# A change to a kernel

A Trainium2 kernel in Tile for eight cores. Each change is traced through the code before it is run; then its result is given, and at the end why.

## The inputs

From the reference program:

~~~python
kernel_name = 'mk_prb_d1_jaxref_r8_a50ee6'
~~~

The reference program's inputs, by name, type and shape, before any split over the cores:

~~~text
L0_attn_x: bfloat16 [4, 512, 128]
L0_attn_ln1_g: bfloat16 [128]
L0_attn_ln1_b: bfloat16 [128]
L0_attn_ln2_g: bfloat16 [128]
L0_attn_ln2_b: bfloat16 [128]
L0_attn_W_qkv: bfloat16 [128, 384]
L0_attn_W_O: bfloat16 [128, 128]
L0_attn_b_O: bfloat16 [128]
L0_attn_W_ug: bfloat16 [128, 256]
L0_attn_b_ug: bfloat16 [256]
L0_attn_B_w: bfloat16 [128, 128]
L0_attn_A: bfloat16 [128]
L0_attn_C_w: bfloat16 [128, 128]
L0_attn_mlp_W1: bfloat16 [128, 512]
L0_attn_mlp_b1: bfloat16 [512]
L0_attn_mlp_W2: bfloat16 [512, 128]
L0_attn_mlp_b2: bfloat16 [128]
L0_ffn_router_ln_w: bfloat16 [128]
L0_ffn_router_ln_b: bfloat16 [128]
L0_ffn_router_w: bfloat16 [128, 8]
L0_ffn_router_b: bfloat16 [8]
L0_ffn_exp_ln_w: bfloat16 [8, 128]
L0_ffn_exp_ln_b: bfloat16 [8, 128]
L0_ffn_w1: bfloat16 [8, 128, 512]
L0_ffn_b1: bfloat16 [8, 512]
L0_ffn_w2: bfloat16 [8, 512, 128]
L0_ffn_b2: bfloat16 [8, 128]
L0_ffn_out_ln_w: bfloat16 [128]
L0_ffn_out_ln_b: bfloat16 [128]
~~~

## The kernel

This version passes the check below.

~~~python
import numpy as np
import ml_dtypes
import concourse.bass as bass
from concourse import mybir
from concourse.libnrt import CoreAddress, get_dma_mask_from_physical, logical_to_physical_core_id
A = mybir.ActivationFunctionType
ALU = mybir.AluOpType
AX = mybir.AxisListType
BF = mybir.dt.bfloat16
F32 = mybir.dt.float32
U32 = mybir.dt.uint32
ET = mybir.EngineType
EPS = 1e-5
NEG = -1.0e30
def input_shard_spec():
    return {"L0_attn_x": (("core_a", "core_b"), None, None)}
def _tables():
    c = np.arange(128)
    ident = np.concatenate([np.eye(128), -np.eye(128)], axis=1).astype(np.float32)
    qsel = (c[:, None] % 32 == (c[None, :] // 64) * 16 + c[None, :] % 16).astype(np.float32)
    hmask = ((c[:, None] // 8) % 4 == np.arange(4)[None, :]).astype(np.float32)
    iota = np.tile(np.arange(8, dtype=np.float32)[None, :], (128, 1))
    cst = np.concatenate([qsel, hmask, iota], axis=1)
    q = c[:, None] % 32
    kk = np.arange(64)[None, :]
    band = (kk > q) & (kk <= q + 32)
    m = np.where(band, 0.0, NEG).astype(np.float32)
    m0 = np.where(band & (kk >= 32), 0.0, NEG).astype(np.float32)
    dyn = np.zeros((2, 128, 514), np.float32)
    for h in range(2):
        for b in range(8):
            dyn[h, :, b * 64:(b + 1) * 64] = m0 if (h == 0 and b == 0) else m
        dyn[h, :, 512] = float(h)
    bf = ml_dtypes.bfloat16
    return ident.astype(bf), cst.astype(bf), dyn.astype(bf)
def kernel(tc, ins, outs):
    nc = tc.nc
    I = {k.replace("L0_", ""): v for k, v in ins.items()}
    out = outs[0]
    id_np, cst_np, dyn_np = _tables()
    id_d = nc.inline_tensor(id_np, name="id_tab")
    cst_d = nc.inline_tensor(cst_np, name="cst_tab")
    dyn_d = nc.inline_tensor(dyn_np, name="dyn_tab")
    PE, ACT, DVE, POOL, SP = nc.tensor, nc.scalar, nc.vector, nc.gpsimd, nc.sync
    with tc.sbuf_pool(name="sb", bufs=1) as sb, tc.psum_pool(name="ps", bufs=1) as ps, \
            tc.manual_schedule(engines={ET.PE, ET.Activation, ET.DVE, ET.Pool, ET.SP}):
        def T(shape, dt, name):
            return sb.tile(shape, dt, name=name)
        def bank(i, shape, dt, name):
            return ps.tile(list(shape), dt, tag=f"b{i}", bufs=1, name=name)
        def vrow(k):
            return I[k].rearrange("(a d) -> a d", a=1)
        pid = SP.partition_id()
        half = pid % 2
        x0 = I["attn_x"][0]
        x_t = T([128, 4, 128], BF, "x_t")
        id2 = T([128, 256], BF, "id2")
        ident, nident = id2[:, 0:128], id2[:, 128:256]
        rows1 = T([128, 128], BF, "rows1")
        rowsB = T([128, 128], BF, "rowsB")
        rowsC = T([128, 128], BF, "rowsC")
        b1r = T([128, 512], BF, "b1r")
        epst = T([128, 6], F32, "epst")
        mx = [T([128, 8], BF, f"mx{g}") for g in range(4)]
        wide = T([128, 512], BF, "wide")
        cst = T([128, 140], BF, "cst")
        DVE.memset(wide[:], 0.0)
        DVE.memset(rows1[:], 0.0)
        DVE.memset(rowsB[:], 0.0)
        DVE.memset(epst[:, 0:1], EPS)
        DVE.memset(epst[:, 1:2], EPS * EPS)
        DVE.memset(epst[:, 2:4], -0.5)
        DVE.memset(epst[:, 4:5], float(np.log(2.0)))
        DVE.memset(rowsC[:], 0.0)
        POOL.memset(b1r[:], 0.0)
        b2t = T([128, 128], BF, "b2t")
        gateb = T([128, 2, 128], BF, "gateb")
        DVE.memset(b2t[:], 0.0)
        every = T([128, 8, 256], BF, "every")
        va = T([128, 4, 16, 2, 9], BF, "va")
        DVE.memset(va[:], 0.0)
        DVE.memset(va[0:64, :, :, 0, 8], 1.0)
        DVE.memset(va[64:128, :, :, 1, 8], 1.0)
        RB = dict(rlw=0, rlb=1, A=2, b_ug=3, ew=5, eb=13)
        RC = dict(ln2_g=0, ln2_b=1, b_O=2, mb2=3, rb=4)
        ACT.dma_start(out=x_t[:, 0:2, :], in_=x0[0:256, :].rearrange("(p a) d -> p a d", a=2))
        ACT.dma_start(out=id2[:], in_=id_d[:, :])
        ACT.dma_start(out=rows1[0:1, :], in_=vrow("attn_ln1_g"))
        ACT.preload_act_table_set("natural_log_exp_and_others")
        SP.dma_start(out=x_t[:, 2:4, :], in_=x0[bass.ds(half * 256, 256), :].rearrange("(p a) d -> p a d", a=2))
        SP.dma_start(out=rows1[1:2, :], in_=vrow("attn_ln1_b"))
        wqkv = T([128, 384], BF, "wqkv")
        SP.dma_start(out=wqkv[:], in_=I["attn_W_qkv"][:, :])
        SP.dma_start(out=cst[:], in_=cst_d[:, :])
        dyn = T([128, 514], BF, "dyn")
        SP.dma_start(out=dyn[:], in_=dyn_d[bass.ds(half, 1), :, :].rearrange("a p f -> p (a f)"))
        POOL.dma_start(out=rowsB[0:1, :], in_=vrow("ffn_router_ln_w"))
        POOL.dma_start(out=rowsB[1:2, :], in_=vrow("ffn_router_ln_b"))
        POOL.dma_start(out=rowsB[5:13, :], in_=I["ffn_exp_ln_w"][:, :])
        POOL.dma_start(out=rowsB[13:21, :], in_=I["ffn_exp_ln_b"][:, :])
        POOL.dma_start(out=rowsB[2:3, :], in_=vrow("attn_A"))
        POOL.dma_start(out=rowsB[3:5, :], in_=I["attn_b_ug"].rearrange("(a d) -> a d", d=128))
        wug = T([128, 256], BF, "wug")
        SP.dma_start(out=wug[:], in_=I["attn_W_ug"][:, :])
        bw = T([128, 128], BF, "bw")
        SP.dma_start(out=bw[:], in_=I["attn_B_w"][:, :])
        rw_b = T([128, 8], BF, "rw_b")
        SP.dma_start(out=rw_b[:], in_=I["ffn_router_w"][:, :])
        SP.dma_start(out=b1r[0:8, :], in_=I["ffn_b1"][:, :])
        SP.dma_start(out=b1r[8:9, :], in_=vrow("attn_mlp_b1"))
        w1 = T([128, 8, 512], BF, "w1")
        w2 = T([128, 8, 4, 128], BF, "w2")
        w1v = I["ffn_w1"].rearrange("e h i -> h e i")
        w2v = I["ffn_w2"].rearrange("e (p c) h -> p e c h", c=4)
        def ldw1(e):
            SP.dma_start(out=w1[:, e:e + 2, :], in_=w1v[:, e:e + 2, :])
        def ldw2(e):
            SP.dma_start(out=w2[:, e:e + 2], in_=w2v[:, e:e + 2])
        ldw1(0)
        SP.dma_start(out=rowsC[4:5, 0:8], in_=vrow("ffn_router_b"))
        wo = T([128, 128], BF, "wo")
        SP.dma_start(out=wo[:], in_=I["attn_W_O"][:, :])
        cwc = T([128, 2, 128], BF, "cwc")
        SP.dma_start(out=cwc[:, 0, :], in_=I["attn_C_w"][:, :])
        SP.dma_start(out=rowsC[2:3, :], in_=vrow("attn_b_O"))
        ldw1(2)
        SP.dma_start(out=rowsC[0:1, :], in_=vrow("attn_ln2_g"))
        SP.dma_start(out=rowsC[1:2, :], in_=vrow("attn_ln2_b"))
        ldw2(0)
        SP.dma_start(out=b2t[0:8, :], in_=I["ffn_b2"][:, :])
        ldw1(4)
        mw1 = T([128, 512], BF, "mw1")
        SP.dma_start(out=mw1[:], in_=I["attn_mlp_W1"][:, :])
        ldw2(2)
        mw2 = T([128, 4, 128], BF, "mw2")
        SP.dma_start(out=mw2[:], in_=I["attn_mlp_W2"].rearrange("(p c) h -> p c h", c=4))
        ldw1(6)
        ldw2(4)
        ldw2(6)
        owb = T([128, 3, 128], BF, "owb")
        SP.dma_start(out=owb[:, 2, :], in_=vrow("attn_mlp_b2").to_broadcast([128, 128]))
        SP.dma_start(out=owb[:, 0, :], in_=vrow("ffn_out_ln_w").to_broadcast([128, 128]))
        SP.dma_start(out=owb[:, 1, :], in_=vrow("ffn_out_ln_b").to_broadcast([128, 128]))
        SP.dma_start(out=every[:].rearrange("p r d -> p (r d)"), in_=I["ffn_w2"][0:4].rearrange("e (p c) h -> (e p) (c h)", c=16))
        st = T([128, 4, 6], F32, "st")
        mv = T([128, 4, 2], F32, "mv")
        rA = T([128, 2], F32, "rA")
        rA2 = [T([128, 1], F32, f"rA2_{t}") for t in range(2)]
        r1 = T([128, 2], F32, "r1")
        xhf = T([128, 2, 128], F32, "xhf")
        xhb = T([128, 2, 128], BF, "xhb")
        identf = T([128, 128], F32, "identf")
        POOL.tensor_copy(identf[:], ident)
        cf = T([128, 12], F32, "cf")
        hmask, iota = cf[:, 0:4], cf[:, 4:12]
        qsel = cst[:, 0:128]
        wdr = T([128, 128], BF, "wdr")
        rwf = T([128, 8], F32, "rwf")
        flag = T([128, 1], F32, "flag")
        def stats(h):
            for t in (2 * h, 2 * h + 1):
                DVE.bn_stats(st[:, t, :], x_t[:, t, :])
            for t in (2 * h, 2 * h + 1):
                DVE.bn_aggr(mv[:, t, :], st[:, t, :])
            if h:
                lnv = [T([128, 1], F32, f"lnv{t}") for t in range(2)]
                for t in range(2):
                    ACT.activation(lnv[t][:], mv[:, 2 + t, 1:2], A.Ln, scale=1.0 + EPS, bias=epst[:, 1:2])
                for t in range(2):
                    ACT.activation(rA2[t][:], lnv[t][:], A.Exp, scale=-0.5)
            else:
                lnv = T([128, 2], F32, "lnvp")
                ACT.activation(lnv[:], mv[:, 0:2, 1], A.Ln, scale=1.0 + EPS, bias=epst[:, 1:2])
                ACT.activation(rA[:], lnv[:], A.Exp, scale=-0.5)
        stats(0)
        stats(1)
        Sg = [bank(g, (128, 512), F32, f"S{g}") for g in range(4)]
        for _ in range(8):
            PE.matmul(Sg[3][:], wide[:, 0:128], wide[:], start=True, stop=True)
        colp = bank(4, (128, 128), BF, "colp")
        PE.transpose(colp[:], rows1[:], ident)
        cols1 = T([128, 2], F32, "cols1")
        xTp = bank(5, (128, 2, 128), BF, "xTp")
        for t in (1, 0):
            DVE.tensor_scalar(xhb[:, t, :], x_t[:, t, :], mv[:, t, 0:1], rA[:, t:t + 1], op0=ALU.subtract, op1=ALU.mult)
            PE.transpose(xTp[:, t, :], xhb[:, t, :], ident)
        DVE.tensor_copy(cols1[:], colp[:, 0:2])
        xa = T([128, 512], BF, "xa")
        nat = lambda ap: ap.rearrange("p (q a) -> p a q", a=2)
        ACT.activation(nat(xa[:, 0:256]), xTp[:], A.Identity, scale=cols1[:, 0:1], bias=cols1[:, 1:2])
        colBp = bank(4, (128, 128), BF, "colBp")
        xho = T([128, 2, 128], BF, "xho")
        xTb = [bank(i, (128, 128), BF, f"xTb{i}") for i in (7, 6)]
        for t in range(2):
            DVE.tensor_scalar(xho[:, t, :], x_t[:, 2 + t, :], mv[:, 2 + t, 0:1], rA2[t][:], op0=ALU.subtract, op1=ALU.mult)
        POOL.tensor_scalar(xhf[:, 0, :], x_t[:, 2, :], mv[:, 2, 0:1], rA2[0][:], op0=ALU.subtract, op1=ALU.mult)
        POOL.tensor_copy(cf[:], cst[:, 128:140])
        POOL.tensor_scalar(xhf[:, 1, :], x_t[:, 3, :], mv[:, 3, 0:1], rA2[1][:], op0=ALU.subtract, op1=ALU.mult)
        PE.transpose(xTb[0][:], xho[:, 0, :], ident)
        PE.transpose(xTb[1][:], xho[:, 1, :], ident)
        for _ in range(2):
            PE.matmul(Sg[3][:], wide[:, 0:128], wide[:], start=True, stop=True)
        PE.transpose(colBp[:], rowsB[:], ident)
        DVE.tensor_scalar(nat(xa[:, 256:512])[:, 1, :], xTb[1][:], cols1[:, 0:1], cols1[:, 1:2], op0=ALU.mult, op1=ALU.add)
        ACT.activation(nat(xa[:, 256:512])[:, 0, :], xTb[0][:], A.Identity, scale=cols1[:, 0:1], bias=cols1[:, 1:2])
        cols = T([128, 21], F32, "cols")
        DVE.tensor_copy(cols[:], colBp[:, 0:21])
        lnv1 = T([128, 2], F32, "lnv1")
        ACT.activation(lnv1[:], mv[:, 2:4, 1], A.Ln, scale=1.0, bias=epst[:, 0:1])
        ACT.activation(r1[:], lnv1[:], A.Exp, scale=-0.5, bias=epst[:, 4:5])
        xhT = T([128, 256], BF, "xhT")
        POOL.tensor_tensor(wdr[:], bw[:], wug[:, 0:128], op=ALU.add)
        POOL.tensor_copy(flag[:], dyn[:, 512:513])
        POOL.tensor_copy(rwf[:], rw_b[:])
        def dummy(t, n):
            o = t[:].rearrange("p a b -> p (a b)") if len(t.shape) == 3 else t[:]
            for _ in range(n):
                PE.matmul(o, wide[:, 0:128], wide[:], start=True, stop=True)
        def col(name, j=0):
            return cols[:, RB[name] + j:RB[name] + j + 1]
        ib = lambda r: ident[:, r:r + 1].to_broadcast([128, 128])
        qps = [bank(i, (128, 8, 16), F32, f"qp{i}") for i in (7, 6)]
        for i in range(2):
            PE.matmul(qps[i][:].rearrange("p b q -> p (b q)"), wqkv[:, 0:128], xa[:, 256 + 128 * i:384 + 128 * i], start=True, stop=True)
        kp = bank(5, (128, 288), F32, "kp")
        PE.matmul(kp[:], wqkv[:, 128:256], xa[:, 224:512], start=True, stop=True)
        xn2 = T([128, 2, 128], BF, "xn2")
        def xn2_op(t):
            POOL.tensor_scalar(xn2[:, t, :], x_t[:, 2 + t, :], mv[:, 2 + t, 0:1], r1[:, t:t + 1], op0=ALU.subtract, op1=ALU.mult)
        qeA = T([128, 8, 4, 16], BF, "qeA")
        qeB = T([128, 8, 4, 16], BF, "qeB")
        kT = T([128, 288], BF, "kT")
        for h4 in range(4):
            ACT.mul(qeA[:, :, h4, :], qps[0][:], hmask[:, h4:h4 + 1])
        DVE.tensor_tensor(qeB[:], qps[1][:].unsqueeze(2).to_broadcast([128, 8, 4, 16]), hmask.unsqueeze(1).unsqueeze(3).to_broadcast([128, 8, 4, 16]), op=ALU.mult)
        DVE.tensor_copy(kT[:], kp[:])
        def qe(gs, b):
            t = qeA if b < 4 else qeB
            return t[gs, 2 * (b % 4):2 * (b % 4) + 2]
        shq = lambda ap: ap.rearrange("p (s h q) -> p s h q", s=2, h=4)
        dynw = dyn[:, 0:512].rearrange("p (b k) -> p b k", k=64)
        for g in range(4):
            gs = slice(32 * g, 32 * g + 32)
            for s in range(2):
                PE.matmul(Sg[g][64 * s:64 * s + 64, 0:384].rearrange("p (b k) -> p b k", k=48), qsel[gs, 64 * s:64 * s + 64], dynw[gs, :, 16 * s:16 * s + 48], start=True, stop=False, tile_position=(32 * g, 64 * s))
        xTo = bank(4, (128, 2, 128), F32, "xTo")
        for t in range(2):
            PE.transpose(xTo[:, t, :], xhf[:, t, :], identf[:])
        dummy(Sg[3], 0)
        for b in range(8):
            for g in range(4):
                gs = slice(32 * g, 32 * g + 32)
                for s in range(2):
                    PE.matmul(Sg[g][64 * s:64 * s + 64, b * 48:(b + 1) * 48], qe(gs, b)[:, s].rearrange("p h q -> p (h q)"), kT[gs, b * 32 + 16 * s:b * 32 + 16 * s + 48], start=False, stop=(b == 7), tile_position=(32 * g, 64 * s))
        xh32 = T([128, 256], F32, "xh32")
        ACT.copy(xh32[:], xTo[:].rearrange("p a q -> p (a q)"))
        ACT.copy(xhT[:], xh32[:])
        xr = T([128, 256], F32, "xr")
        ACT.activation(xr[:], xh32[:], A.Identity, scale=col("rlw"), bias=col("rlb"))
        def va_copy(i, copy):
            rs = slice(64 * i, 64 * i + 64)
            copy(va[rs, :, :, i, 0:8], vp[rs, :, :].rearrange("p b (h d) -> p b h d", d=8))
        xes, hes = {}, {}
        def prep(e):
            xe = sb.tile([128, 256], BF, tag="xe", bufs=8, name=f"xe{e}")
            POOL.tensor_scalar(xe[:], xhT[:], col("ew", e), col("eb", e), op0=ALU.mult, op1=ALU.add)
            hes[e] = sb.tile([128, 4, 256], BF, tag="he", bufs=8, name=f"he{e}")
            xes[e] = xe
        pT = T([128, 4, 4, 128], BF, "pT")
        ST = {}
        def st_blk(gbs):
            for g, i in gbs:
                ST[g] = bank(i, (128, 4, 128), F32, f"ST{g}")
            for b in range(8):
                for g, i in gbs:
                    gs = slice(32 * g, 32 * g + 32)
                    c0 = (b % 2) * 64
                    o = ST[g][c0:c0 + 64, b // 2, :].rearrange("p (h s q) -> p s h q", s=2, h=4)
                    PE.matmul(o, kT[gs, b * 32:b * 32 + 64], qe(gs, b), start=(b < 2), stop=False, tile_position=(32 * g, c0))
                    PE.matmul(o, dyn[gs, b * 64:b * 64 + 64], shq(qsel[gs, :]), start=False, stop=False, tile_position=(32 * g, c0))
        def reduce(g):
            DVE.tensor_reduce(mx[g][:], Sg[g][:, 0:384].rearrange("p (b k) -> p b k", k=48), axis=AX.X, op=ALU.max)
        def submax(g):
            for b in range(8):
                c0 = (b % 2) * 64
                PE.matmul(ST[g][c0:c0 + 64, b // 2, :].rearrange("p (h s q) -> p s h q", s=2, h=4), mx[g][:, b:b + 1].to_broadcast([128, 64]), shq(nident), start=False, stop=(b >= 6), tile_position=(0, c0))
        def ex(g):
            ACT.activation(pT[:, g, :, :], ST[g][:], A.Exp, scale=float(8 ** -0.5))
        st_blk([(0, 7), (1, 6), (2, 5), (3, 4)])
        reduce(0)
        prep(0)
        POOL.tensor_scalar(cwc[:, 1, :], cwc[:, 0, :], -1.0, None, op0=ALU.mult)
        for e in range(1, 8):
            prep(e)
            if e in (2, 3):
                xn2_op(e - 2)
        POOL.memset(gateb[:], 0.0)
        submax(0)
        ex(0)
        vp = bank(0, (128, 4, 128), F32, "vp")
        for b in range(8):
            c0 = (b % 2) * 64
            PE.matmul(vp[c0:c0 + 64, b // 2, :], xa[:, 224 + 32 * b:288 + 32 * b], wqkv[:, 256:384], start=True, stop=True, tile_position=(0, c0))
        va_copy(0, ACT.copy)
        reduce(1)
        submax(1)
        ex(1)
        dp = bank(1, (128, 512), F32, "dp")
        PE.matmul(dp[:], rowsB[:], ident[:, RB["b_ug"]:RB["b_ug"] + 1].to_broadcast([128, 512]), start=True, stop=False)
        PE.matmul(dp[:], wdr[:], xa[:], start=False, stop=True)
        reduce(2)
        submax(2)
        ex(2)
        reduce(3)
        va_copy(1, DVE.tensor_copy)
        submax(3)
        ex(3)
        ACT.preload_act_table_set("gelu_and_others")
        sT0 = T([128, 256], F32, "sT0")
        s0 = T([128, 1], F32, "s0")
        sT = T([128, 256], BF, "sT")
        DVE.tensor_tensor_scan(sT0[:], col("A").to_broadcast([128, 256]), dp[:, 0:256], 0.0, op0=ALU.mult, op1=ALU.add)
        DVE.tensor_scalar(s0[:], sT0[:, 255:256], flag[:], None, op0=ALU.mult)
        DVE.tensor_tensor_scan(sT[:], col("A").to_broadcast([128, 256]), dp[:, 256:512], s0[:], op0=ALU.mult, op1=ALU.add)
        gp = bank(3, (128, 2, 128), F32, "gp")
        for t in range(2):
            PE.matmul(gp[:, t, :], xa[:, 256 + t:512:2], wug[:, 128:256], start=True, stop=False)
            PE.matmul(gp[:, t, :], ib(RB["b_ug"] + 1), rowsB[:], start=False, stop=True)
        pk = bank(2, (128, 56), F32, "pk")
        pks = T([128, 56], F32, "pks")
        b1c = pks[:, 0:36].rearrange("p (c e) -> p c e", e=9)
        colC = pks[:, 36:38]
        lg = pks[:, 40:56].rearrange("p (t e) -> p t e", e=8)
        for c in range(4):
            PE.matmul(pk[:, 9 * c:9 * c + 9], b1r[:, c::4], ident[:, 0:9], start=True, stop=True)
        PE.matmul(pk[:, 36:38], rowsC[:], ident[:, 0:2], start=True, stop=True)
        PE.matmul(pk[:, 38:40], rowsC[:], ident[:, 0:2], start=True, stop=True)
        PE.matmul(pk[:, 40:56].rearrange("p (t e) -> p t e", e=8), ib(RC["rb"]), rowsC[:, 0:8].unsqueeze(1).to_broadcast([128, 2, 8]), start=True, stop=False)
        for t in range(2):
            PE.matmul(pk[:, 40 + 8 * t:48 + 8 * t], xr[:, t * 128:(t + 1) * 128], rwf[:], start=False, stop=(t == 1))
        DVE.tensor_copy(pks[:], pk[:])
        hps, hcyc, ncyc = {}, (7, 5, 3), [0]
        mode = {(0, 0): "P", (4, 0): "P", (8, 0): "P", (5, 1): "D", (6, 1): "D"}
        def hbank(name):
            ncyc[0] += 1
            return bank(hcyc[(ncyc[0] - 1) % 3], (128, 2, 256), F32, name)
        def up_pe(e, j):
            hp = hbank("hp")
            m = mode.get((e, j), "A")
            for c in range(2):
                cc = 2 * j + c
                if m == "P":
                    PE.matmul(hp[:, c, :], b1r[:, cc::4], ident[:, e:e + 1].to_broadcast([128, 256]), start=True, stop=False)
                lhs, rhs = (mw1[:, cc::4], hT[:]) if e == 8 else (w1[:, e, cc::4], xes[e][:])
                PE.matmul(hp[:, c, :], lhs, rhs, start=(m != "P"), stop=True)
            if m == "D":
                hq = sb.tile([128, 2, 256], F32, tag="hq", bufs=3, name="hq")
                DVE.tensor_tensor(hq[:], hp[:], b1c[:, 2 * j:2 * j + 2, e].unsqueeze(2).to_broadcast([128, 2, 256]), op=ALU.add)
                hp = hq
            hps[e, j] = hp
        def up_act(e, j):
            hp = hps[e, j]
            if mode.get((e, j), "A") == "A":
                for c in range(2):
                    cc = 2 * j + c
                    ACT.activation(hes[e][:, cc, :], hp[:, c, :], A.Gelu, bias=b1c[:, cc, e:e + 1])
            else:
                ACT.activation(hes[e][:, 2 * j:2 * j + 2, :], hp[:], A.Gelu)
        def up(e, j):
            up_pe(e, j)
            up_act(e, j)
        up_pe(0, 0)
        up_act(0, 0)
        m8 = T([128, 2, 8], F32, "m8")
        i8 = T([128, 2, 8], U32, "i8")
        for t in range(2):
            DVE.max(m8[:, t, :], lg[:, t, :])
        for u in range(2):
            DVE.max_index(i8[:, u, :], m8[:, u, :], lg[:, u, :])
        ov = bank(6, (128, 16, 2, 9), F32, "ov")
        def pv(g):
            for h4 in range(4):
                for p in range(4):
                    h = 4 * g + h4
                    PE.matmul(ov[32 * p:32 * p + 32, h], pT[:, g, p, h4 * 32:h4 * 32 + 32], va[:, p, h], start=True, stop=True, tile_position=(0, 32 * p))
        for g in range(4):
            pv(g)
        rec = T([128, 16, 2], F32, "rec")
        DVE.reciprocal(rec[:], ov[:, :, :, 8])
        dm = T([128, 2], F32, "dm")
        DVE.tensor_tensor(dm[:], m8[:, :, 0], m8[:, :, 1], op=ALU.subtract)
        idf = T([128, 2, 2], F32, "idf")
        DVE.tensor_copy(idf[:], i8[:, :, 0:2])
        th = T([128, 2, 128], F32, "th")
        tg = T([128, 2], F32, "tg")
        ACT.activation(th[:], gp[:], A.Tanh, scale=0.5)
        ACT.activation(tg[:], dm[:], A.Tanh, scale=0.5)
        up(0, 1)
        pm = [bank(2 * t, (128, 2, 128), F32, f"pm{t}") for t in range(2)]
        def pm_y(t):
            PE.matmul(pm[t][:].rearrange("p a d -> p (a d)"), sT[:, t::2], cwc[:].rearrange("p a d -> p (a d)"), start=True, stop=False)
            PE.matmul(pm[t][:], ib(RC["b_O"]), rowsC[:].unsqueeze(1).to_broadcast([128, 2, 128]), start=False, stop=False)
            PE.matmul(pm[t][:, 0, :], ident, xn2[:, t, :], start=False, stop=False)
        pm_y(0)
        up(1, 0)
        gw = T([128, 2, 2], F32, "gw")
        oh = T([128, 2, 2, 8], F32, "oh")
        gate = T([128, 2, 8], F32, "gate")
        ob = T([128, 2, 128], BF, "ob")
        oT = T([128, 256], BF, "oT")
        oTp = bank(4, (128, 256), BF, "oTp")
        for t in range(2):
            DVE.tensor_tensor(ob[:, t, :].rearrange("p (h d) -> p h d", d=8), ov[:, :, t, 0:8], rec[:, :, t].unsqueeze(2).to_broadcast([128, 16, 8]), op=ALU.mult)
            PE.transpose(oTp[:, t * 128:(t + 1) * 128], ob[:, t, :], ident)
        DVE.tensor_copy(oT[:].rearrange("p (c b q) -> p b c q", b=2, q=32), oTp[:].rearrange("p (b c q) -> p b c q", b=2, q=32))
        DVE.tensor_tensor(oh[:], iota.unsqueeze(1).unsqueeze(1).to_broadcast([128, 2, 2, 8]), idf[:].unsqueeze(3).to_broadcast([128, 2, 2, 8]), op=ALU.is_equal)
        DVE.tensor_scalar(gw[:, :, 0], tg[:], 0.5, 0.5, op0=ALU.mult, op1=ALU.add)
        DVE.tensor_scalar(gw[:, :, 1], tg[:], -0.5, 0.5, op0=ALU.mult, op1=ALU.add)
        DVE.tensor_tensor(oh[:], oh[:], gw[:].unsqueeze(3).to_broadcast([128, 2, 2, 8]), op=ALU.mult)
        pm_y(1)
        DVE.tensor_tensor(gate[:], oh[:, :, 0, :], oh[:, :, 1, :], op=ALU.add)
        POOL.tensor_copy(gateb[:, :, 0:8], gate[:])
        up(1, 1)
        for t in range(2):
            PE.matmul(pm[t][:], oT[:, t::2], wo[:].unsqueeze(1).to_broadcast([128, 2, 128]), start=False, stop=True)
        up(2, 0)
        x1 = T([128, 2, 128], F32, "x1")
        st2 = T([128, 2, 6], F32, "st2")
        mv2 = T([128, 2, 2], F32, "mv2")
        rr2 = T([128, 2], F32, "rr2")
        for t in range(2):
            DVE.tensor_tensor(x1[:, t, :], pm[t][:, 1, :], th[:, t, :], op=ALU.mult)
        for t in range(2):
            DVE.tensor_tensor(x1[:, t, :], pm[t][:, 0, :], x1[:, t, :], op=ALU.add)
        for t in range(2):
            DVE.bn_stats(st2[:, t, :], x1[:, t, :])
        for t in range(2):
            DVE.bn_aggr(mv2[:, t, :], st2[:, t, :])
        DVE.tensor_scalar(rr2[:], mv2[:, :, 1], 4.0 * EPS, None, op0=ALU.add)
        POOL.tensor_tensor(rr2[:], rr2[:], epst[:, 2:4], op=ALU.pow)
        acc = T([128, 2, 128], F32, "acc")
        def eos(e):
            return [bank(i, (128, 128), F32, f"eo{t}") for t, i in enumerate(((6, 1), (0, 2))[e % 2])]
        def down_mm(eo, e, t, c):
            PE.matmul(eo[t][:], hes[e][:, c, t * 128:(t + 1) * 128], w2[:, e, c, :], start=(c == 0), stop=(c == 3))
        def accum(eo, e, t):
            if e == 0:
                DVE.tensor_scalar(acc[:, t, :], eo[t][:], gate[:, t, e:e + 1], None, op0=ALU.mult)
            else:
                DVE.scalar_tensor_tensor(acc[:, t, :], eo[t][:], gate[:, t, e:e + 1], acc[:, t, :], op0=ALU.mult, op1=ALU.add)
        def down_pe(e):
            eo = eos(e)
            for t in range(2):
                for c in range(4):
                    down_mm(eo, e, t, c)
            return eo
        def down_dve(eo, e):
            for t in range(2):
                accum(eo, e, t)
        def down(e):
            down_dve(down_pe(e), e)
        down(0)
        up(2, 1)
        gTp = bank(4, (128, 256), BF, "gTp")
        for t in range(2):
            PE.transpose(gTp[:, t * 128:(t + 1) * 128], gateb[:, t, :], ident)
        gT = T([128, 256], BF, "gT")
        DVE.tensor_copy(gT[:], gTp[:])
        hb = T([128, 2, 128], BF, "hb")
        for t in range(2):
            DVE.tensor_scalar(hb[:, t, :], x1[:, t, :], mv2[:, t, 0:1], rr2[:, t:t + 1], op0=ALU.subtract, op1=ALU.mult)
        up(3, 0)
        eo1 = down_pe(1)
        accum(eo1, 1, 0)
        up(3, 1)
        up(4, 0)
        eo = down_pe(2)
        up(4, 1)
        accum(eo1, 1, 1)
        down_dve(eo, 2)
        hTp = bank(4, (128, 256), BF, "hTp")
        for t in range(2):
            PE.transpose(hTp[:, t * 128:(t + 1) * 128], hb[:, t, :], ident)
        hT = T([128, 256], BF, "hT")
        DVE.tensor_scalar(hT[:], hTp[:], colC[:, 0:1], colC[:, 1:2], op0=ALU.mult, op1=ALU.add)
        up(5, 0)
        eo = eos(3)
        for c in range(4):
            down_mm(eo, 3, 0, c)
        up(5, 1)
        for c in range(4):
            down_mm(eo, 3, 1, c)
        down_dve(eo, 3)
        mh = T([128, 4, 256], BF, "mh")
        hes[8] = mh
        bp = bank(4, (128, 2, 128), F32, "bp")
        for t in range(2):
            PE.matmul(bp[:, t, :], gT[:, t * 128:(t + 1) * 128], b2t[:], start=True, stop=True)
        up(8, 0)
        down(4)
        DVE.tensor_tensor(acc[:], acc[:], bp[:], op=ALU.add)
        up(8, 1)
        xx1 = T([128, 2, 128], F32, "xx1")
        s3 = T([128, 2, 128], F32, "s3")
        xob = T([128, 2, 128], F32, "xob")
        obf = owb[:, 1, :].unsqueeze(1).to_broadcast([128, 2, 128])
        POOL.tensor_tensor(xob[:], x_t[:, 2:4, :], obf, op=ALU.add)
        POOL.tensor_tensor(xob[:], xob[:], owb[:, 2, :].unsqueeze(1).to_broadcast([128, 2, 128]), op=ALU.add)
        POOL.tensor_scalar(xx1[:], x1[:], 0.5, None, op0=ALU.mult)
        POOL.tensor_tensor(xx1[:], xx1[:], xob[:], op=ALU.add)
        up(6, 0)
        eo = eos(5)
        for c in range(4):
            down_mm(eo, 5, 0, c)
        up(6, 1)
        for c in range(4):
            down_mm(eo, 5, 1, c)
        down_dve(eo, 5)
        mo = bank(4, (128, 2, 128), F32, "mo")
        for u in range(2):
            for c in range(4):
                PE.matmul(mo[:, u, :], mh[:, c, u * 128:(u + 1) * 128], mw2[:, c, :], start=(c == 0), stop=(c == 3))
        DVE.tensor_tensor(s3[:], mo[:], xx1[:], op=ALU.add)
        h7 = []
        for t in range(2):
            h7.append(bank(hcyc[(ncyc[0] + t) % 3], (128, 4, 128), F32, f"h7_{t}"))
            for cc in range(4):
                PE.matmul(h7[t][:, cc, :], b1r[:, cc::4], ident[:, 7:8].to_broadcast([128, 128]), start=True, stop=False)
                PE.matmul(h7[t][:, cc, :], w1[:, 7, cc::4], xes[7][:, t * 128:(t + 1) * 128], start=False, stop=True)
            ACT.activation(hes[7][:, :, t * 128:(t + 1) * 128], h7[t][:], A.Gelu)
        down(6)
        ACT.preload_act_table_set("natural_log_exp_and_others")
        with tc.collective(replica_groups=[list(range(8))], shared_outs=[every[:]], sems=1) as cc:
            (recv,) = cc.sems
            st3 = T([128, 2, 6], F32, "st3")
            mv3 = T([128, 2, 2], F32, "mv3")
            rr3 = [T([128, 1], F32, f"rr3_{t}") for t in range(2)]
            f = T([128, 2, 128], F32, "f")
            fin = T([128, 2, 128], BF, "fin")
            def centre(t):
                DVE.scalar_tensor_tensor(f[:, t, :], acc[:, t, :], mv3[:, t, 0:1], owb[:, 0, :], op0=ALU.subtract, op1=ALU.mult)
            def final(t):
                DVE.scalar_tensor_tensor(fin[:, t, :], f[:, t, :], rr3[t][:], s3[:, t, :], op0=ALU.mult, op1=ALU.add)
            eo7 = eos(7)
            for t in range(2):
                for c in range(4):
                    down_mm(eo7, 7, t, c)
            accum(eo7, 7, 0)
            DVE.bn_stats(st3[:, 0, :], acc[:, 0, :])
            accum(eo7, 7, 1)
            DVE.bn_aggr(mv3[:, 0, :], st3[:, 0, :])
            DVE.bn_stats(st3[:, 1, :], acc[:, 1, :])
            DVE.bn_aggr(mv3[:, 1, :], st3[:, 1, :])
            for t in range(2):
                ACT.activation(rr3[t][:], mv3[:, t, 1:2], A.Ln, scale=1.0, bias=epst[:, 0:1])
            for t in range(2):
                ACT.activation(rr3[t][:], rr3[t][:], A.Exp, scale=-0.5)
            centre(0)
            centre(1)
            final(0)
            final(1)
            finf = fin[:].rearrange("p a d -> p (a d)")
            for arm in tc.SwitchCoreId([ET.Pool], n=128):
                base, r = arm.logical - arm.logical % 8, arm.logical % 8
                phys = [logical_to_physical_core_id(base + k, arm.node_id_4) for k in range(8)]
                masks = [get_dma_mask_from_physical(phys[k], phys[0]) for k in range(8)]
                if r:
                    to = CoreAddress.from_physical(phys[0])
                    cc.remote_dma(every[:, r, :], finf, remote_sem=recv, pid=to.pnc, routing_id=to.rid, dma_engine_mask=masks[r])
                else:
                    cc.wait_entry_barrier(synchronizes=[every[:]])
                    cc.wait_inc(recv, sum(bin(m).count("1") for m in masks[1:]), acquire=[every[:]])
        ov_ = out.rearrange("b (h p a) d -> p (b h) (a d)", h=2, a=2)
        SP.dma_start(out=ov_[:, 0], in_=finf)
        SP.dma_start(out=ov_[:, 1:4], in_=every[:, 1:4])
        ACT.dma_start(out=ov_[:, 4:8], in_=every[:, 4:8])
~~~

## The check

Each version is built for the chip and then run in the instruction-level simulator with its race detector on. The run must end, and the outputs must be finite and agree with the reference within bounds. A version can fail by a data race, a semaphore race, a deadlock, NaN or inf, wrong values, a read of memory that it has not written, or a refusal by the build. The simulator fills memory that was never written with NaN and refuses most reads of bytes that still belong to an earlier tile. Tile gives a tile its slot at its first write; tiles of one tag take their slots in the order in which the code first writes them, while other ready work may be reordered; a deadlock over slots is found when the kernel is built. The race detector takes semaphore waits and drains, with what follows from them, as order. Queue order serves between TensorE's matmuls and transposes, except in the row-tile case below; on another engine it does not order a compute instruction's write after an earlier compute instruction's read, whatever the distance. It also counts as data races, when nothing orders them, two engines on one PSUM bank and 32-partition quadrant, reads included; two matmuls from different row tiles of one tiling mode into one bank and quadrant; and two Pool instructions in which different Q7 cores both read or both write the same 16 partitions, the cores being counted from each operand's start partition. A wait on an engine's compute instruction covers its earlier compute instructions. Most reads of SBUF or PSUM bytes last written under another tensor's name are refused, padding included.

## Change 1, to the kernel above

~~~diff
--- before.py
+++ after.py
@@ -77,10 +77,8 @@
         gateb = T([128, 2, 128], BF, "gateb")
         DVE.memset(b2t[:], 0.0)
         every = T([128, 8, 256], BF, "every")
-        va = T([128, 4, 16, 2, 9], BF, "va")
-        DVE.memset(va[:], 0.0)
-        DVE.memset(va[0:64, :, :, 0, 8], 1.0)
-        DVE.memset(va[64:128, :, :, 1, 8], 1.0)
+        va = T([128, 4, 16, 9], BF, "va")
+        DVE.memset(va[:, :, :, 8], 1.0)
         RB = dict(rlw=0, rlb=1, A=2, b_ug=3, ew=5, eb=13)
         RC = dict(ln2_g=0, ln2_b=1, b_O=2, mb2=3, rb=4)
         ACT.dma_start(out=x_t[:, 0:2, :], in_=x0[0:256, :].rearrange("(p a) d -> p a d", a=2))
@@ -257,9 +255,6 @@
         ACT.copy(xhT[:], xh32[:])
         xr = T([128, 256], F32, "xr")
         ACT.activation(xr[:], xh32[:], A.Identity, scale=col("rlw"), bias=col("rlb"))
-        def va_copy(i, copy):
-            rs = slice(64 * i, 64 * i + 64)
-            copy(va[rs, :, :, i, 0:8], vp[rs, :, :].rearrange("p b (h d) -> p b h d", d=8))
         xes, hes = {}, {}
         def prep(e):
             xe = sb.tile([128, 256], BF, tag="xe", bufs=8, name=f"xe{e}")
@@ -301,19 +296,19 @@
         for b in range(8):
             c0 = (b % 2) * 64
             PE.matmul(vp[c0:c0 + 64, b // 2, :], xa[:, 224 + 32 * b:288 + 32 * b], wqkv[:, 256:384], start=True, stop=True, tile_position=(0, c0))
-        va_copy(0, ACT.copy)
         reduce(1)
         submax(1)
         ex(1)
-        dp = bank(1, (128, 512), F32, "dp")
-        PE.matmul(dp[:], rowsB[:], ident[:, RB["b_ug"]:RB["b_ug"] + 1].to_broadcast([128, 512]), start=True, stop=False)
-        PE.matmul(dp[:], wdr[:], xa[:], start=False, stop=True)
         reduce(2)
         submax(2)
         ex(2)
+        dp = bank(1, (128, 512), F32, "dp")
+        PE.matmul(dp[:, 0:256], rowsB[:], ident[:, RB["b_ug"]:RB["b_ug"] + 1].to_broadcast([128, 256]), start=True, stop=False)
         reduce(3)
-        va_copy(1, DVE.tensor_copy)
+        DVE.tensor_copy(va[:, :, :, 0:8], vp[:].rearrange("p b (h d) -> p b h d", d=8))
         submax(3)
+        PE.matmul(dp[:, 256:512], rowsB[:], ident[:, RB["b_ug"]:RB["b_ug"] + 1].to_broadcast([128, 256]), start=False, stop=False)
+        PE.matmul(dp[:], wdr[:], xa[:], start=False, stop=True)
         ex(3)
         ACT.preload_act_table_set("gelu_and_others")
         sT0 = T([128, 256], F32, "sT0")
@@ -382,7 +377,9 @@
             for h4 in range(4):
                 for p in range(4):
                     h = 4 * g + h4
-                    PE.matmul(ov[32 * p:32 * p + 32, h], pT[:, g, p, h4 * 32:h4 * 32 + 32], va[:, p, h], start=True, stop=True, tile_position=(0, 32 * p))
+                    for u in range(2):
+                        rs = slice(64 * u, 64 * u + 64)
+                        PE.matmul(ov[32 * p:32 * p + 32, h, u], pT[rs, g, p, h4 * 32:h4 * 32 + 32], va[rs, p, h], start=True, stop=True, tile_position=(64 * u, 32 * p))
         for g in range(4):
             pv(g)
         rec = T([128, 16, 2], F32, "rec")
~~~

### Trace

1. The hunks in order.
   - Hunk 1: `va` goes from `[128, 4, 16, 2, 9]` to `[128, 4, 16, 9]`. The zero fill and the two half-partition one-fills go. One `DVE.memset(va[:, :, :, 8], 1.0)` replaces them.
   - Hunk 2: `va_copy` is removed.
   - Hunk 3: `va_copy(0, ACT.copy)` goes, and one `DVE.tensor_copy` of all 128 partitions from `vp` (bank 0) takes the place of `va_copy(1, ...)`. `dp` (bank 1) is created after `ex(2)`. Its bias matmul is split into columns 0:256 with `start=True` and 256:512 with `start=False`, the latter after `submax(3)`, followed by the full-width `wdr` matmul.
   - Hunk 4: each `pv` matmul (128 rows, 18 columns) becomes two, u = 0 and 1, with 64 rows, 9 columns, `tile_position=(64 * u, 32 * p)`, into `ov` (bank 6).

2. `va`, bytes and writers. Every element is written before `pv`: column 8 by the memset, columns 0:8 by `DVE.tensor_copy(va[:, :, :, 0:8], vp[:].rearrange("p b (h d) -> p b h d", d=8))`. The shapes are `[128,4,16,8]` on both sides, since 128 = 16·8. The tile shrinks from 1152 to 576 bf16 elements per partition, so space is no issue. The output is bf16 in SBUF, and one PSUM input is legal for VectorE. The two writes touch disjoint columns.

3. `vp`, bank 0. Its eight matmuls write `vp[c0:c0 + 64, b // 2, :]`. For b = 0, rows 0–63 of block 0; b = 1, rows 64–127 of block 0; b = 7, rows 64–127 of block 3. All 128 × 4 × 128 values are written before the copy. Row start is 0 and K = 128 throughout, so no row tiles differ. The next bank-0 tile is `pm[0]`, after the copy in code order, and the tile framework makes it wait for the release. One reader engine instead of two cannot collide with itself. This closes.

4. Is anything lost with the removed ACT copy? It produced only `va[0:64, ...]`, which the DVE copy now covers. ACT goes straight from `ex(0)` to `ex(1)`, and its waits are generated from tile accesses, so no hand-counted semaphore is off. Nothing else calls `va_copy`.

5. `dp`, accumulation bits. Does the second half add onto stale data? The first matmul has `start=True` on `dp[:, 0:256]`. By the Trainium skill's PSUM page, a first matmul clears the written bits over the entire 2 KiB bank in each quadrant it writes. Its output has 128 partitions, so all four quadrants are cleared. Columns 256:512 then have clear bits, and `PE.matmul(dp[:, 256:512], ..., start=False, stop=False)` overwrites and sets them. `PE.matmul(dp[:], wdr[:], xa[:], start=False, stop=True)` then adds in all 512 columns. The bias is present once per column, as before. Between the two halves only `submax(3)` runs on PE, into `ST[3]` in bank 4, so bank 1 is not cleared again. Values hold.

6. `dp`, slot. Bank 1 was `Sg[1]`, whose last reader is `reduce(1)`, earlier than `dp`'s first write both before and after the change. PE order now is `submax(2)`, first `dp`, `submax(3)`, which waits for `reduce(3)`, then the rest of `dp`. `reduce(3)` needs only `Sg[3]`, already complete. The DVE copy between `reduce(3)` and the scan needs only `vp`, and the scan's `dp` read follows on the DVE. No cycle of waits appears.

7. `pv` algebra. `ST[g]` was filled with `c0 = (b % 2) * 64` and `b // 2`, so `pT[rs, g, p, ...]` with rs at 64u holds block b = 2p + u. `va[rs, p, h]` holds the values of that same block, from step 3. Each u sums only its own 64 keys, plus the ones column at index 8. The output `ov[32p:32p+32, h, u]` is 32 × 9, and the lhs slice is `[64, 32]`. That equals what the zero-padded `va` gave before. `ov` is fully written: 16 heads × 2 × 9 columns in four quadrants, 288 fp32 values = 1152 bytes, inside one bank. Each matmul has `start=True`, which clears bits but not data, so earlier results survive and nothing accumulates.

8. `pv` tile positions. The row start is 64·u and matches the operands' partition start (`rs`). The column start 32·p matches the output partitions. Both are multiples of 32, as the TensorE page requires, so the operands look legal. The array tile is 64 rows by 32 columns in both cases.

9. Do the two u matmuls come from different row tiles into one bank and quadrant? Trips by hand:
   - g = 0, h4 = 0, p = 0: u = 0 has position (0, 0), writes bank 6, partitions 0–31, columns 0–8. u = 1 has position (64, 0), writes bank 6, partitions 0–31, columns 9–17.
   - g = 1, h4 = 2, p = 2 (h = 6): positions (0, 64) and (64, 64), both bank 6, partitions 64–95.
   - g = 3, h4 = 3, p = 3 (h = 15): positions (0, 96) and (64, 96), both bank 6, partitions 96–127.

   In every trip the row tiles differ, the tiling mode is the same, and bank and quadrant are the same. The byte ranges are disjoint, but the Trainium skill's PSUM page says different row tiles may not access one PSUM bank at the same time, that software must order them, and that such pairs raise a collision or give wrong sums.

10. Does anything order the two? Both are on PE and adjacent. Queue order serves between TensorE instructions except across row tiles of one tiling mode in one bank and quadrant, which is this case. The tile framework gives two TensorE writes to one tile queue order only, and advises a separate PSUM tile per row tile; here both u share `ov`. No other engine touches `ov` between the u = 0 and u = 1 writes, as the first reader is `DVE.reciprocal` after all 128 matmuls. No wait or drain stands between them.

11. Contrast with the other row-tiled code. `Sg[g]` uses row tile 32g, and bank g belongs to that g alone; the s loop changes only the column. `ST[g]` likewise has its own bank (7, 6, 5, 4) for each row tile. `submax` uses K = 128 at row 0. So the change makes `ov` the first tile that two row tiles of one mode share. The old `pv` had `tile_position=(0, 32 * p)` with all 128 rows, which meets no such rule.

12. Weighing. `va`, `vp`, `dp` and the slots hold. The one fault is the `ov` pair of step 9, present from the first `pv` trip on every schedule with no order to rescue it. Values in the simulator would be right, so the race detector is what should stop it: a PSUM conflict in bank 6 between row tiles 0 and 64. A refusal of the 64 × 32 tile by the build is a small remainder. The forecast is a data race.

Verdict before the run: it fails with a data race (chance of passing: 4 in 100).

### Result

The version failed with a data race.

~~~text
concourse.bass_interp.WorkerRaceCondition: Worker process crashed during simulation: 1 (exit code 1), 2 (exit code 1), 3 (exit code 1), 4 (exit code 1), 5 (exit code 1), 6 (exit code 1), 7 (exit code 1), 8 (exit code 1)
Worker 1 raised bass_rust.PsumBankConflict: PSUM bank conflict (core 0): PE WRITE(ov_547) and the earlier PE WRITE(ov_547) both use PSUM bank 7, partitions 0-31, and nothing orders them: the earlier instruction is PE instruction #432 and engine PE is only synchronized with PE instructions through #360. PSUM collision: two Tensor Engine matmuls from different row tiles (stationary operands at SBUF partitions 0 and 64, tiling mode 64x32) write the same PSUM bank quadrant (partitions 0-31 and 0-31) without ordering. The PE array runs different row tiles of one tiling mode concurrently; on trn2 th [cut]
Prior Instruction I-548 :  PE Matmult wait:S[Activation_88]>=19 out=[dt.float32@ov_547_set:[[288, 32], [1, 9]]] in=[dt.bfloat16@va_130_set:[[576, 64], [1, 9]], dt.bfloat16@pT_360_set:[[2048, 64], [1, 32]]] start_tensor_calc=True stop_tensor_calc=True tile_size=(64, 32) tile_position=(0, 0) ldweights=False  layer=timed_kernel
Current Instruction I-549 :  PE Matmult out=[dt.float32@ov_547_set+9:[[288, 32], [1, 9]]] in=[dt.bfloat16@va_130_set+36864:[[576, 64], [1, 9]], dt.bfloat16@pT_360_set+131072:[[2048, 64], [1, 32]]] start_tensor_calc=True stop_tensor_calc=True tile_size=(64, 32) tile_position=(64, 0) ldweights=False  layer=timed_kernel
Prior Instruction Traceback:
File "kernel.py", line 384, in kernel
pv(g)
File "kernel.py", line 382, in pv
PE.matmul(ov[32 * p:32 * p + 32, h, u], pT[rs, g, p, h4 * 32:h4 * 32 + 32], va[rs, p, h], start=True, stop=True, tile_position=(64 * u, 32 * p))
~~~

## Trying a fix

Step 9 found it: I-548 at `tile_position=(0, 0)` and I-549 at (64, 0) are its first trip, both writing `ov_547`, partitions 0-31, without ordering. The message's bank 7 holds tag `b6`. Give each row tile its own bank; `b1` is free once the scans have read `dp`.

~~~diff
--- before.py
+++ after.py
@@ -373,5 +373,5 @@
         for u in range(2):
             DVE.max_index(i8[:, u, :], m8[:, u, :], lg[:, u, :])
-        ov = bank(6, (128, 16, 2, 9), F32, "ov")
+        ov = [bank(i, (128, 16, 9), F32, f"ov{u}") for u, i in enumerate((6, 1))]
         def pv(g):
             for h4 in range(4):
@@ -380,9 +380,10 @@
                     for u in range(2):
                         rs = slice(64 * u, 64 * u + 64)
-                        PE.matmul(ov[32 * p:32 * p + 32, h, u], pT[rs, g, p, h4 * 32:h4 * 32 + 32], va[rs, p, h], start=True, stop=True, tile_position=(64 * u, 32 * p))
+                        PE.matmul(ov[u][32 * p:32 * p + 32, h], pT[rs, g, p, h4 * 32:h4 * 32 + 32], va[rs, p, h], start=True, stop=True, tile_position=(64 * u, 32 * p))
         for g in range(4):
             pv(g)
         rec = T([128, 16, 2], F32, "rec")
-        DVE.reciprocal(rec[:], ov[:, :, :, 8])
+        for u in range(2):
+            DVE.reciprocal(rec[:, :, u], ov[u][:, :, 8])
         dm = T([128, 2], F32, "dm")
         DVE.tensor_tensor(dm[:], m8[:, :, 0], m8[:, :, 1], op=ALU.subtract)
@@ -408,5 +409,5 @@
         oTp = bank(4, (128, 256), BF, "oTp")
         for t in range(2):
-            DVE.tensor_tensor(ob[:, t, :].rearrange("p (h d) -> p h d", d=8), ov[:, :, t, 0:8], rec[:, :, t].unsqueeze(2).to_broadcast([128, 16, 8]), op=ALU.mult)
+            DVE.tensor_tensor(ob[:, t, :].rearrange("p (h d) -> p h d", d=8), ov[t][:, :, 0:8], rec[:, :, t].unsqueeze(2).to_broadcast([128, 16, 8]), op=ALU.mult)
             PE.transpose(oTp[:, t * 128:(t + 1) * 128], ob[:, t, :], ident)
         DVE.tensor_copy(oT[:].rearrange("p (c b q) -> p b c q", b=2, q=32), oTp[:].rearrange("p (b c q) -> p b c q", b=2, q=32))
~~~

Row tile 0 now writes only tag `b6` and row tile 64 only `b1`. Each tile takes 16 × 9 × 4 = 576 bytes of its 2048-byte bank. `b1` passes from `dp` to `ov1` to `eo1` of `eos(0)`; the scans precede `pv` and the `ob` reads precede `down(0)`, so no slot cycle appears. Every reader of `ov` is converted. The remaining risk is a fault in the split `dp` group or `va` copy that the first race hid; their bits and bytes check out. Chance of passing: 90 in 100.

The patched version passed the check.

The run confirms that a bank per row tile removes the conflict and that moving `b1` from `dp` to `ov1` to `eo1` leaves no slot deadlock; it was not made on a chip. The patch cures the fault and keeps the whole change. It gives up an overlap: the first row tile 64 matmul of `pv`, and PE work queued behind it, must now wait until both scans have read `dp`. No other printed place needs mending.

## Why change 1 failed

The rule comes from the message, and the Trainium skill's PSUM page agrees: two matmuls from different row tiles of one tiling mode may not use one PSUM bank and 32-partition quadrant unless something orders them. Before the change, one 128-row matmul at row 0 with the zero-padded `va` had a single row tile.

The hazard is real on the chip too: the PSUM page records error 1004 for such writes at 4 or more fp32 columns, and here there are 9. This kernel itself was not run on a chip.

The trace in hindsight. The forecast was right, by the right cause: steps 9 and 10 decided it.

One detail is false: steps 1, 9 and 12 place the writes in "bank 6", which is only the number in the pool tag `b6`, not the PSUM bank that the message names. The pair shares one tile, so the finding stands.

Recounted: 64 `pv` matmuls before the change and 128 after it, 288 fp32 values or 1152 bytes in `ov`, and 576 elements in `va`. Step 12's "Values in the simulator would be right" is a guess about the failing version, whose run stopped at the race. The patched version keeps the new `va`, the single `vp` copy and the split `dp` bias, and its pass bears out steps 2 to 5 for the simulator. Step 6 holds too, though the patched version adds `ov1` as the next tile in `b1`.

To carry over. When two matmuls come from different row tiles of one tiling mode, as after a split along the contraction rows, check that their outputs do not share both a PSUM bank and a 32-partition quadrant, or that a wait orders them, even if their columns are disjoint.
